# A change to a kernel

A Trainium2 kernel in raw Bass. Each change is traced through the code before it is run; then its result is given, and at the end why.

## The inputs

From the reference program:

~~~python
kernel_name = 'mk_decoder_postln_d1_seqx_r8_3b9038'
~~~

The reference program's inputs, by name, type and shape:

~~~text
x: float32 [4, 256, 256]
itok_BxS_13_99985: int32 [4, 256]
ctx_2048: float32 [4, 256, 256]
L0_attn_Wq: float32 [64, 256]
L0_attn_Wk: float32 [64, 256]
L0_attn_Wv: float32 [256, 256]
L0_attn_Wo: float32 [256, 256]
L0_ffn_Wr: float32 [256, 4]
L0_ffn_br: float32 [4]
L0_ffn_Wg: float32 [4, 256, 1024]
L0_ffn_Wu: float32 [4, 256, 1024]
L0_ffn_Wd: float32 [4, 1024, 256]
~~~

## The kernel

This version passes the check below. Parts that the changes do not touch are left out, as marked.

~~~python
from contextlib import ExitStack
import numpy as np
import concourse.bass as bass
from concourse import mybir
ALU = mybir.AluOpType
ACT = mybir.ActivationFunctionType
AX = mybir.AxisListType
F32 = mybir.dt.float32
F32R = mybir.dt.float32r
BF16 = mybir.dt.bfloat16
I32 = mybir.dt.int32
P = 128
D = 256
DK = D // P
BATCH, SEQ = 4, 256
TOKENS = BATCH * SEQ
CHUNKS = TOKENS // P
RANK = 64
E = 4
VOCAB = 12500
PER_EXPERT = VOCAB // E
F = 1024
NQ = 4
FQ = F // NQ
T = (TOKENS + E * (P - 1)) // P
EPS = 1e-5
FAR = float(1 << 20)
LOG, TOK, ROW = D, D + E, 264
XL = D + E
QKW = DK * 2 * RANK
REGION = TOKENS
BLOCKS2 = E * (REGION // P) + 1
PIECE = 512
GU = DK * 2 * FQ
CHUNK = GU + (FQ // P) * D
SLOTS = 3
CW = E + D + E
EARLY = 3
LATE = T - EARLY
SORTED = BATCH - 1
ROUTED = 7
WHOLE1 = -(-(TOKENS - E * (P - 1)) // P)
BLOCKS = E * CHUNKS
GROUPS = [(0, 3), (3, 5), (5, 7), (7, 9), (9, 11)]
ADDED_BY_PE = (T - 2, T - 1)
GROUP_OF = {t: n for n, (a, b) in enumerate(GROUPS) for t in range(a, b)}
GROUP_ENDING = {b - 1: n for n, (a, b) in enumerate(GROUPS)}
def route_kernel(nc, aw, xT_in, x_in, ids_in, wr_in, br_in, ctx_in, ctxn_in, wffn_in, out):
    scr1 = nc.dram_tensor("x1_sorted", (T * P, ROW), F32).ap()
    scr2 = nc.dram_tensor("x2_sorted", (BLOCKS2 * P, ROW), F32).ap()
    with ExitStack() as ctx:
        def sb(name, shape, dt=F32):
            return ctx.enter_context(nc.sbuf_tensor(name, shape, dt))
        def sem(name):
            return ctx.enter_context(nc.semaphore(name))
        w_hi = sb("w_hi", [P, 2 * E * CHUNK], F32R)
        w_lo = sb("w_lo", [P, 2 * E * CHUNK], F32R)
# ... lines 58 to 61 left out
        rows = sb("rows", [P, T, ROW])
        buf = sb("buf", [P, T, ROW])
        gate = sb("gate", [P, 2, FQ])
        hid = sb("hid", [P, 2, FQ])
        ones_f = sb("ones_f", [P, P])
# ... lines 67 to 75 left out
        ident = sb("ident", [P, P])
# ... lines 77 to 90 left out
        mhalf = sb("mhalf", [P, T])
# ... lines 92 to 114 left out
        past = sb("past", [P, T, E - 1])
        expert = sb("expert", [P, T])
        off1 = sb("off1", [P, T], I32)
        off2 = sb("off2", [P, T], I32)
        row2 = sb("row2", [P, T], I32)
        outidx = sb("outidx", [P, T], I32)
        negmax = sb("negmax", [P, 2, 2])
        esum = sb("esum", [P, 2, 2])
        rinv = sb("rinv", [P, 2, 2])
        stats = sb("stats", [P, 2, 6])
        mv = sb("mv", [P, 2, 2, 2])
        rstd = sb("rstd", [P, 2, 2])
        lmax = sb("lmax", [P, T])
        lw = sb("lw", [P, T, E + 1])
        lwmax = sb("lwmax", [P, T])
        lexp = sb("lexp", [P, T, E])
        lsum = sb("lsum", [P, T])
        topw = sb("topw", [P, T])
        reach = rows[:, T - 3, 0:CHUNKS * BLOCKS].rearrange("p (c j) -> p c j", c=CHUNKS)
        has_slot = rows[:, T - 2:T, :].rearrange("p t c -> p (t c)")[:, 0:T * BLOCKS].rearrange("p (t j) -> p t j", t=T)
        cut = [0]
        def carve(n):
            cut[0] += n
            return arena[:, cut[0] - n:cut[0]]
        xT = carve(DK * TOKENS).rearrange("p (k n) -> p k n", k=DK)
        awt = carve(DK * (2 * RANK + 2 * D))
        wqk = awt[:, 0:DK * 2 * RANK].rearrange("p (k n) -> p k n", k=DK)
        wv = awt[:, 256:256 + DK * D].rearrange("p (k n) -> p k n", k=DK)
        woT = awt[:, 768:768 + DK * D].rearrange("p (k n) -> p k n", k=DK)
        wvo = carve(DK * D).rearrange("p (k n) -> p k n", k=DK)
        zt = carve(2 * 2 * D).rearrange("p (b c d) -> p b c d", b=2, c=2)
        at = carve(2 * 2 * SEQ).rearrange("p (b i j) -> p b i j", b=2, i=2)
        aT = carve(2 * 2 * SEQ).rearrange("p (b j i) -> p b j i", b=2, j=2)
        qk = carve(2 * 2 * SEQ).rearrange("p (b w i) -> p b w i", b=2, w=2)[0:RANK]
        mT = qk[0:E].rearrange("p b w i -> p b (w i)")
        acc = arena[:, 0:T * D].rearrange("p (t d) -> p t d", t=T)
        is_slot = arena[:, T * D:T * D + T * BLOCKS].rearrange("p (t j) -> p t j", t=T)
        HALF = E * CHUNK
        CTXN, CTX = E * DK * D, E * DK * CW
        phase2 = w_hi[:, HALF + CTXN:HALF + CTXN + CTX + 4 * D].bitcast(F32)
        ctx_f = phase2[:, 0:CTX]
        ctx4 = ctx_f.rearrange("p (e k n) -> p e k n", e=E, k=DK)
        x1T = [phase2[:, CTX + i * D:CTX + (i + 1) * D] for i in range(2)]
        h1T = [phase2[:, CTX + (2 + i) * D:CTX + (3 + i) * D] for i in range(2)]
        ctxn = w_hi[:, HALF:HALF + CTXN].bitcast(F32).rearrange("p (e k f) -> p e k f", e=E, k=DK)
        def x2s(t, part):
            o = t * 2 * D + part * D
            return xr[:, o:o + D]
        bank = [ctx.enter_context(nc.psum_tensor(f"bank{i}", [P, 512], F32)) for i in range(8)]
# ... lines 164 to 170 left out
        fA, fH, fY = [bank[1], bank[5]], [bank[2], bank[6]], [bank[3], bank[4]]
# ... lines 172 to 184 left out
        negmax_ready, o_read = sem("negmax_ready"), sem("o_read")
        var_ready, rstd_ready, row_ready = sem("var_ready"), sem("rstd_ready"), sem("row_ready")
        split_hi, split_lo, split_lo_dve = sem("split_hi"), sem("split_lo"), sem("split_lo_dve")
        dve_step = sem("dve_step")
        x_done, xhi_done, xlo_done, g_done = (sem(n) for n in ("x_done", "xhi_done", "xlo_done", "g_done"))
        silu_done, h_done, ht_done, hhi_done, hlo_done = (
            sem(n) for n in ("silu_done", "h_done", "ht_done", "hhi_done", "hlo_done"))
        y_done, y_read = sem("y_done"), sem("y_read")
        d_ctxn = sem("d_ctxn")
        br_done, wrc_ready, m_done, router = (
            sem(n) for n in ("br_done", "wrc_ready", "m_done", "router"))
        mT_done, mT_copied = sem("mT_done"), sem("mT_copied")
        aggr_ready, x1_copied, h1_copied = sem("aggr_ready"), sem("x1_copied"), sem("h1_copied")
        aggr2_ready, rstd2_ready = sem("aggr2_ready"), sem("rstd2_ready")
        pool_step, valid_step, valid_ready = sem("pool_step"), sem("valid_step"), sem("valid_ready")
        y_evicted = sem("y_evicted")
        nrs_ready, shift2_ready = sem("nrs_ready"), sem("shift2_ready")
        x2_ready, nmr_ready = sem("x2_ready"), sem("nmr_ready")
        mask_ready, r_done, slot_ready = (sem(n) for n in ("mask_ready", "r_done", "slot_ready"))
        tables, row_table = sem("tables"), sem("row_table")
        lexp_done, topw_ready = sem("lexp_done"), sem("topw_ready")
        out_ready = sem("out_ready")
        LN1, LN3 = 0, CHUNKS
        PIECES = CHUNK // PIECE
        LO_BY_DVE = range(4, 12)
        def wait_los(eng, end):
            by_dve = sum(k < end for k in LO_BY_DVE)
            if by_dve:
                eng.wait_ge(split_lo_dve, by_dve)
            if end > by_dve:
                eng.wait_ge(split_lo, end - by_dve)
        def piece_list(n):
            got = []
            for i in range(PIECES):
                q, e = divmod(n, E)
                o = ((q % 2) * E + e) * CHUNK + i * PIECE
                got.append((stage[:, n % SLOTS, i * PIECE:(i + 1) * PIECE], w_hi[:, o:o + PIECE], w_lo[:, o:o + PIECE]))
            return got
        all_pieces = [(n, i) + p for n in range(NQ * E) for i, p in enumerate(piece_list(n))]
        Q_PIECES = E * PIECES
        ACT_SPLITS = [2, 1, 3, 2, 2, 2]
        POOL_SPLITS = [4, 0, 0, 0, 0]
        assert sum(ACT_SPLITS) == sum(POOL_SPLITS) + len(LO_BY_DVE) == Q_PIECES
        share = [0, 1, 1, 2, 1, 2, 1, 2, 1, 1, 0]
        assert sum(share) == Q_PIECES and len(share) == T
        def quarter_pieces(q, t):
            a = q * Q_PIECES + sum(share[:t])
            return range(a, a + share[t])
        CONSTS = 23
        items = [(q, t) for q in range(NQ) for t in range(T)]
        block = ctx.enter_context(nc.Block())
        @block.sync
        def _(sp):
            xT_rows = xT_in.rearrange("p (k n) -> p k n", k=DK)
            def load_chunk(n):
                if n >= SLOTS:
                    wait_los(sp, (n - SLOTS + 1) * PIECES)
                sp.dma_start(stage[:, n % SLOTS, :], wffn_in[n]).then_inc(d_chunk[n % SLOTS], 16)
            sp.dma_start(awt[:, 0:QKW], aw[:, 0:QKW]).then_inc(d_aqk, 16)
            sp.dma_start(xT[:, :, 0:SEQ], xT_rows[:, :, 0:SEQ]).then_inc(d_xT0, 16)
            sp.dma_start(awt[:, QKW:], aw[:, QKW:]).then_inc(d_avo, 16)
            sp.dma_start(xT[:, :, SEQ:], xT_rows[:, :, SEQ:]).then_inc(d_xT, 16)
            load_chunk(0)
            sp.dma_start(buf[:, 0:CHUNKS, 0:D], x_in.rearrange("p (c d) -> p c d", c=CHUNKS)).then_inc(d_x, 16)
            sp.wait_ge(pad_ready, 1)
            sp.dma_start(scr1[WHOLE1 * P:T * P, :].rearrange("(p r) c -> p r c", p=P),
                         padrow[:].unsqueeze(1).broadcast_to([P, T - WHOLE1, ROW])).then_inc(d_init1, 16)
            load_chunk(1)
            sp.dma_start(ctxn, ctxn_in.rearrange("p (e k f) -> p e k f", e=E, k=DK)).then_inc(d_ctxn, 16)
            load_chunk(2)
            sp.dma_start(ctx4[:, :, :, E:E + D], ctx_in.rearrange("p (e k d) -> p e k d", e=E, k=DK)).then_inc(d_ctx, 16)
            load_chunk(3)
            pads2 = scr2.rearrange("(p r) c -> p r c", p=P)
            HALF2 = BLOCKS2 // 2
            sp.dma_start(pads2[:, 0:HALF2, :], padrow[:].unsqueeze(1).broadcast_to([P, HALF2, ROW])).then_inc(d_init2, 16)
            def sorted_rows(t):
                sp.dma_start(rows[:, t, :], scr1[t * P:(t + 1) * P, :]).then_inc(d_rows[t], 16)
            sp.wait_ge(d_scat1[0], 16 * 2 * SORTED)
            for t in range(EARLY):
                sorted_rows(t)
            sp.wait_ge(d_scat1[1], 16 * (CHUNKS - 2 * SORTED))
            for t in range(EARLY, T):
                sorted_rows(t)
            sp.dma_start(pads2[:, HALF2:BLOCKS2, :],
                         padrow[:].unsqueeze(1).broadcast_to([P, BLOCKS2 - HALF2, ROW])).then_inc(d_init2, 16)
            for n in range(E, E + SLOTS):
                load_chunk(n)
            def first_row(t):
                return sp.value_load(row2[0:1, t:t + 1], min_val=0, max_val=(BLOCKS2 - 1) * P)
            def routed_row(t, r):
                sp.dma_start(rows[:, t, :], scr2[bass.ds(r, P), :]).then_inc(d_rows[t], 16)
            sp.wait_ge(row_table, 1)
            r = [first_row(t) for t in range(EARLY)]
            sp.wait_ge(d_scat2[0], 16 * ROUTED)
            for t in range(EARLY):
                routed_row(t, r[t])
            sp.wait_ge(row_table, 2)
            r = {t: first_row(t) for t in range(EARLY, EARLY + 2)}
            sp.wait_ge(d_scat2[1], 16 * (T - ROUTED))
            for t in range(EARLY, T):
                if t not in r:
                    r[t] = first_row(t)
                routed_row(t, r[t])
            for n in range(E + SLOTS, NQ * E):
                load_chunk(n)
            sp.wait_ge(d_out, 16 * T)
        @block.gpsimd
        def _(pool):
            def const(ins):
                ins.then_inc(consts, 1)
                const.n += 1
# ... lines 296 to 324 left out
            const(g.memset(base8[:, :, E:E + 1], FAR / P))
            pool.wait_ge(consts, const.n)
            g.memset(padrow[:, TOK:TOK + 1], FAR).then_inc(pad_ready, 1)
            const(g.affine_select(out=ident[:], in_=ident[:], compare_op=ALU.is_equal, fill=0.0, base=0,
# ... lines 329 to 334 left out
            def split(k):
                _, _, src, hi, lo = all_pieces[k]
                pool.wait_ge(split_hi, k + 1)
                g.tensor_tensor(out=lo, in0=src, in1=hi.bitcast(F32), op=ALU.subtract).then_inc(split_lo, 1)
            def root(n, buf, i):
                pool.wait_ge(var_ready, n + 1)
                g.tensor_tensor(out=rstd[:, buf, i:i + 1], in0=mv[:, buf, i, 1:2], in1=mhalf[:, 0:1],
                                op=ALU.pow).then_inc(rstd_ready, 1)
            def scatter1(c):
                pool.wait_ge(row_ready, c + 1)
                g.indirect_dma_start(out=scr1, out_offset=bass.IndirectOffsetOnAxis(ap=slot1[:, c:c + 1], axis=0),
                                     in_=buf[:, c, :], in_offset=None, bounds_check=T * P - 1,
                                     oob_is_err=False).then_inc(d_scat1[c // (2 * SORTED)], 16)
            done = 0
            for _ in range(POOL_SPLITS[0]):
                split(done)
                done += 1
            pool.wait_ge(route1, 1)
            pool.wait_ge(d_init1, 16)
            for b in range(BATCH):
                for i in range(2):
# ... lines 356 to 363 left out
            def validity():
                for t in range(T):
                    pool.wait_ge(d_rows[t], 16)
                g.tensor_copy(buf[:, :, TOK], rows[:, :, TOK]).then_inc(valid_step, 1)
                g.tensor_scalar(out=valid[:], in0=rows[:, :, TOK], scalar1=float(TOKENS), scalar2=None,
                                op0=ALU.is_lt).then_inc(valid_step, 1)
                pool.wait_ge(valid_step, 2)
                g.tensor_tensor(out=prio2[:], in0=prio[:].unsqueeze(1).broadcast_to([P, T, E]),
                                in1=valid[:].unsqueeze(2).broadcast_to([P, T, E]), op=ALU.mult).then_inc(valid_ready, 1)
            def root2(n):
                a, b = GROUPS[n]
                pool.wait_ge(aggr2_ready, n + 1)
                g.tensor_scalar(out=ve2[:, a:b], in0=mv2[:, a:b, 1], scalar1=EPS, scalar2=None,
                                op0=ALU.add).then_inc(pool_step, 1)
                pool.wait_ge(pool_step, n + 1)
                g.tensor_tensor(out=rstd2[:, a:b], in0=ve2[:, a:b], in1=mhalf[:, a:b],
                                op=ALU.pow).then_inc(rstd2_ready, 1)
            def scatter2(t):
                pool.wait_ge(slot_ready, GROUP_OF[t] + 1)
                pool.wait_ge(x2_ready, t + 1)
                g.indirect_dma_start(out=scr2, out_offset=bass.IndirectOffsetOnAxis(ap=slot2[:, t:t + 1], axis=0),
                                     in_=buf[:, t, :], in_offset=None, bounds_check=E * REGION - 1,
                                     oob_is_err=False).then_inc(d_scat2[t // ROUTED], 16)
            validity()
            root2(0)
            root2(1)
            pool.wait_ge(d_init2, 32)
            for t in range(0, 3):
                scatter2(t)
            root2(2)
            for t in range(3, ROUTED):
                scatter2(t)
            root2(3)
            root2(4)
            for t in range(ROUTED, T):
                scatter2(t)
            for q in range(NQ):
                for t in range(T):
                    if q < NQ - 1:
                        for k in quarter_pieces(q + 1, t):
                            split(k)
            root(LN3, 0, 0)
            for t in range(T):
                if t + 1 < T:
                    root(LN3 + t + 1, (t + 1) % 2, 0)
                pool.wait_ge(out_ready, t + 1)
                g.indirect_dma_start(out=out, out_offset=bass.IndirectOffsetOnAxis(ap=outidx[:, t:t + 1], axis=0),
                                     in_=buf[:, t, 0:D], in_offset=None, bounds_check=TOKENS - 1,
                                     oob_is_err=False).then_inc(d_out, 16)
        @block.tensor
        def _(pe):
            mm, tr = nc.tensor.matmul, nc.tensor.transpose
            def split_mm(dst, xhi, xlo, whi, wlo, start, stop):
                mm(dst, xhi, whi, start=start, stop=False)
                mm(dst, xhi, wlo, start=False, stop=False)
                return mm(dst, xlo, whi, start=False, stop=stop)
            idle_rhs = ones[:].unsqueeze(1).broadcast_to([P, 4, P])
            def idle_products(n):
                for _ in range(n):
                    mm(bank[2][:, :].rearrange("p (a b) -> p a b", a=4), ones[:], idle_rhs, start=True, stop=True)
            def qk_of(b):
                if b >= 1:
                    pe.wait_ge(qk_copied, 2 * b)
                for k in range(DK):
                    last = mm(pQK[:, 0:SEQ], wqk[:, k, :], xT[:, k, b * SEQ:(b + 1) * SEQ],
                              start=k == 0, stop=k == DK - 1)
                last.then_inc(qk_done, 1)
            pe.wait_ge(consts, CONSTS)
# ... lines 432 to 436 left out
            for d in range(DK):
                for k in range(DK):
                    last = mm(pW[:, d * D:(d + 1) * D], wv[:, k, d * P:(d + 1) * P], woT[:, k, :],
                              start=k == 0, stop=k == DK - 1)
            last.then_inc(wvo_done, 1)
# ... lines 442 to 446 left out
            mm(pR1[:, 64:64 + E], ones[:], m1cum[:, CHUNKS, :], start=True, stop=True)
            mm(pR1[:, 72:72 + E], ones[:], m1cum[:, 2 * SORTED, :], start=True, stop=True).then_inc(r1_done, 1)
            pe.wait_ge(d_wr, 32)
            for k in range(DK):
                mm(pWrSum, ones_f[:], wr[:, k, :], start=k == 0, stop=k == DK - 1)
            mm(pBr, one_row[:], br[:], start=True, stop=True).then_inc(br_done, 1)
            offs = {}
            def ctx_off(t):
                offs[t] = pe.value_load(off1[0:1, t:t + 1], min_val=0, max_val=(E - 1) * DK * CW)
                return offs[t]
# ... lines 457 to 475 left out
            def z_of(b):
                pe.wait_ge(wvo_copied, 1)
                if b >= 1:
                    pe.wait_ge(z_copied, b)
                for i in range(2):
                    for k in range(DK):
                        o = b * SEQ + i * P
                        last = mm(pZ[:, i * D:(i + 1) * D], xT[:, k, o:o + P], wvo[:, k, :],
                                  start=k == 0, stop=k == DK - 1)
                last.then_inc(z_done, 1)
            def scores(b):
                pe.wait_ge(qk_copied, 2 * (b + 1))
                if b >= 2:
                    pe.wait_ge(exp_done, 2 * (b - 1))
                for i in range(2):
                    last = mm(pS[b % 2][:, i * SEQ:(i + 1) * SEQ], qk[:, b % 2, 0, i * P:(i + 1) * P],
                              qk[:, b % 2, 1, :], start=True, stop=True)
                last.then_inc(s_done, 1)
            def turn(b):
                pe.wait_ge(exp_done, 2 * (b + 1))
                if b >= 1:
                    pe.wait_ge(aT_copied, b)
                for j in range(2):
                    for i in range(2):
                        last = tr(pT[:, j * SEQ + i * P:j * SEQ + (i + 1) * P],
                                  at[:, b % 2, i, j * P:(j + 1) * P], ident[:])
                last.then_inc(t_done, 1)
            def mix(b):
                pe.wait_ge(aT_copied, b + 1)
                pe.wait_ge(z_copied, b + 1)
                pe.wait_ge(wrc_ready, 1)
                for i in range(2):
                    if b >= 1:
                        pe.wait_ge(o_read, 2 * (b - 1) + i + 1)
                    for j in range(2):
                        last = mm(pO[i][:, 0:D], aT[:, b % 2, j, i * P:(i + 1) * P],
                                  zt[:, b % 2, j, :], start=j == 0, stop=j == 1)
                    last.then_inc(o_done, 1)
# ... lines 514 to 528 left out
            def tx(t):
                pe.wait_ge(d_rows[t], 16)
                if t >= 2:
                    pe.wait_ge(x1_copied, t - 1)
                for k in range(DK):
                    last = tr(pX[t % 2][:, k * P:(k + 1) * P], rows[:, t, k * P:(k + 1) * P], ident[:])
                last.then_inc(x_done, 1)
            def up(t):
                off = offs[t]
                pe.wait_ge(x1_copied, t + 1)
                if t >= 2:
                    pe.wait_ge(h_done, t - 1)
                for k in range(DK):
                    last = mm(pG[t % 2][:, 0:E + D], x1T[t % 2][:, k * P:(k + 1) * P], ctx_f[:, bass.ds(off + k * CW, E + D)],
                              start=k == 0, stop=k == DK - 1)
                last.then_inc(g_done, 1)
                if t + 1 < T:
                    ctx_off(t + 1)
            def th(t):
                pe.wait_ge(h_done, t + 1)
                if t >= 1:
                    pe.wait_ge(h1_copied, t)
                for k in range(DK):
                    last = tr(pH[:, k * P:(k + 1) * P], hid[:, t % 2, k * P:(k + 1) * P], ident[:])
                last.then_inc(ht_done, 1)
            def down(t):
                if t >= 2:
                    pe.wait_ge(y_read, t - 1)
                if t in ADDED_BY_PE:
                    pe.wait_ge(silu_done, t + 1)
# ... lines 559 to 561 left out
                for k in range(DK):
                    last = mm(pY[t % 2][:, 0:D + E], h1T[t % 2][:, k * P:(k + 1) * P],
                              ctx_f[:, bass.ds(off + (k * CW + E), D + E)],
                              start=k == 0 and t not in ADDED_BY_PE, stop=k == DK - 1)
                last.then_inc(y_done, 1)
            def rank(n):
                a, b = GROUPS[n]
                pe.wait_ge(mask_ready, n + 1)
                mm(pR[:, a:b, :], below[:], m2[:, a:b, :], start=False, stop=False, skip_group_check=True)
                for s in range(a, b):
                    end = T + 2 if s < ROUTED else T + 1
                    last = mm(pR[:, s + 1:end, :], ones[:], m2[:, s:s + 1, :].broadcast_to([P, end - s - 1, E + 1]),
                              start=False, stop=s == T - 1, skip_group_check=True)
                last.then_inc(r_done, 1)
# ... lines 576 to 602 left out
            def ftx(t):
                pe.wait_ge(d_rows[t], 32)
                if t >= 2:
                    pe.wait_ge(xlo_done, t - 1)
                for k in range(DK):
                    last = tr(fX[t % 2][:, k * P:(k + 1) * P], rows[:, t, k * P:(k + 1) * P], ident[:])
                last.then_inc(x_done, 1)
            def w_off(j):
                t = items[j][1]
                offs[j] = pe.value_load(off2[0:1, t:t + 1], min_val=0, max_val=(E - 1) * CHUNK)
                return offs[j]
            def fup(j):
                q, t = items[j]
                off = w_off(j)
                if t == 0:
                    wait_los(pe, (q + 1) * Q_PIECES)
                if q == 0:
                    pe.wait_ge(xlo_done, t + 1)
                if j >= 2:
                    pe.wait_ge(h_done, T + j - 1)
                for k in range(DK):
                    w = bass.ds(off + ((q % 2) * E * CHUNK + k * 2 * FQ), 2 * FQ)
                    last = split_mm(fA[j % 2][:, :], x2s(t, 0)[:, k * P:(k + 1) * P], x2s(t, 1)[:, k * P:(k + 1) * P],
                                    w_hi[:, w], w_lo[:, w], k == 0, k == DK - 1)
                last.then_inc(g_done, 1)
            def fth(j):
                pe.wait_ge(h_done, T + j + 1)
                if j >= 2:
                    pe.wait_ge(hlo_done, j - 1)
                for k in range(FQ // P):
                    last = tr(fH[j % 2][:, k * P:(k + 1) * P], hid[:, (T + j) % 2, k * P:(k + 1) * P], ident[:])
                last.then_inc(ht_done, 1)
            def fdown(j):
                q, t = items[j]
                pe.wait_ge(hlo_done, j + 1)
                if j >= 2:
                    pe.wait_ge(y_read, T + j - 1)
                b = j % 2
                off = offs.pop(j)
                for k in range(FQ // P):
                    w = bass.ds(off + ((q % 2) * E * CHUNK + GU + k * D), D)
                    last = split_mm(fY[j % 2][:, 0:D], hT[:, b, 0, k * P:(k + 1) * P], hT[:, b, 1, k * P:(k + 1) * P],
                                    w_hi[:, w], w_lo[:, w], k == 0, k == FQ // P - 1)
                last.then_inc(y_done, 1)
            pe.wait_ge(tables, 2)
            ftx(0)
            rank(4)
            for i in range(len(items) + 2):
                if i == EARLY:
                    fth(i - 1)
                    fdown(i - 2)
                    pe.wait_ge(tables, 3)
                    ftx(i)
                    ftx(i + 1)
                    fup(i)
                else:
                    if i + 1 < T and i + 1 != EARLY:
                        ftx(i + 1)
                    if i == 0:
                        idle_products(3)
                    if i < len(items):
                        fup(i)
                    if 1 <= i <= len(items):
                        fth(i - 1)
                    if i >= 2:
                        fdown(i - 2)
        @block.scalar
        def _(act):
# ... lines 671 to 674 left out
            def copy_qk(b):
                act.wait_ge(qk_done, b + 1)
                if b >= 2:
                    act.wait_ge(s_done, b - 1)
                for w in range(2):
                    a(qk[:, b % 2, w, :], pQK[w * RANK:(w + 1) * RANK, 0:SEQ], ACT.Copy).then_inc(qk_copied, 1)
            def copy_z(b):
                act.wait_ge(z_done, b + 1)
                if b >= 2:
                    act.wait_ge(o_done, 2 * (b - 1))
                a(zt[:, b % 2, :, :].rearrange("p c d -> p (c d)"), pZ[:, :], ACT.Copy).then_inc(z_copied, 1)
            def exps(b):
                act.wait_ge(negmax_ready, b + 1)
                if b >= 2:
                    act.wait_ge(t_done, b - 1)
                for i in range(2):
                    a(at[:, b % 2, i, :], pS[b % 2][:, i * SEQ:(i + 1) * SEQ], ACT.Exp, bias=negmax[:, b % 2, i:i + 1],
                      accum_out=esum[:, b % 2, i:i + 1]).then_inc(exp_done, 1)
            def split(k):
                n, _, src, hi, _ = all_pieces[k]
                act.wait_ge(d_chunk[n % SLOTS], 16 * (n // SLOTS + 1))
                if n >= E:
                    act.wait_ge(y_done, T + (n // E - 1) * T)
                a(hi, src, ACT.Copy).then_inc(split_hi, 1)
            act.wait_ge(consts, CONSTS)
            a(gate[:, 0, 0:1], ones_f[:, 0:1], ACT.Exp)
            done = [0]
            def splits(n):
                for _ in range(n):
                    split(done[0])
                    done[0] += 1
# ... lines 706 to 726 left out
            act.wait_ge(wrc_ready, 1)
            a(ctx4[:, :, :, 0:E], wrc[:].unsqueeze(1).broadcast_to([P, E, DK, E]), ACT.Copy).then_inc(router, 1)
            for h in range(E // 2):
                act.wait_ge(mT_done, h + 1)
# ... lines 731 to 733 left out
            def x1copy(t):
                act.wait_ge(x_done, t + 1)
                if t >= 2:
                    act.wait_ge(g_done, t - 1)
                a(x1T[t % 2], pX[t % 2][:, 0:D], ACT.Copy).then_inc(x1_copied, 1)
            def silu(t):
                act.wait_ge(g_done, t + 1)
                if t >= 2:
                    act.wait_ge(h_done, t - 1)
                a(rows[:, t, LOG:LOG + E], pG[t % 2][:, 0:E], ACT.Copy)
                a(gate[:, t % 2, :], pG[t % 2][:, E:E + D], ACT.Silu).then_inc(silu_done, 1)
            def h1copy(t):
                act.wait_ge(ht_done, t + 1)
                if t >= 2:
                    act.wait_ge(y_done, t - 1)
                a(h1T[t % 2], pH[:, 0:D], ACT.Copy).then_inc(h1_copied, 1)
            def norm2(t):
                act.wait_ge(shift2_ready, t + 1)
                a(buf[:, t, 0:D], buf[:, t, 0:D], ACT.Identity, bias=nmr2[:, t:t + 1],
                  scale=rstd2[:, t:t + 1]).then_inc(x2_ready, 1)
            def shift2(n):
                s, e = GROUPS[n]
                act.wait_ge(rstd2_ready, n + 1)
                a(nrs2[:, s:e], rstd2[:, s:e], ACT.Copy, scale=-1.0).then_inc(nrs_ready, 1)
                act.wait_ge(nrs_ready, n + 1)
                for t in range(s, e):
                    a(nmr2[:, t:t + 1], mv2[:, t, 0:1], ACT.Identity, scale=nrs2[:, t:t + 1]).then_inc(shift2_ready, 1)
            def evict(t):
                act.wait_ge(y_done, t + 1)
                a(buf[:, t, 0:XL], pY[t % 2][:, 0:XL], ACT.Copy).then_inc(y_evicted, 1)
            SHIFT_AT = {6: 0, 9: 1, 10: 2}
            NORMS_AT = {7: (0, 1), 8: (2,), 9: (3, 4), 10: (5, 6)}
# ... lines 766 to 785 left out
            def fxhi(t):
                act.wait_ge(x_done, T + t + 1)
                a(x2s(t, 0), fX[t % 2][:, 0:D], ACT.Copy).then_inc(xhi_done, 1)
            def fsilu(j):
                act.wait_ge(g_done, T + j + 1)
                act.wait_ge(h_done, T + j - 1)
                a(gate[:, (T + j) % 2, :], fA[j % 2][:, 0:FQ], ACT.Silu).then_inc(silu_done, 1)
            def fhhi(j):
                act.wait_ge(ht_done, T + j + 1)
                act.wait_ge(y_done, T + j - 1)
                a(hT[:, j % 2, 0, :], fH[j % 2][:, 0:FQ], ACT.Copy).then_inc(hhi_done, 1)
            def norm_row(t):
                act.wait_ge(nmr_ready, t + 1)
                a(buf[:, t, 0:D], buf[:, t, 0:D], ACT.Identity, bias=nmr[:, t % 2:t % 2 + 1],
                  scale=rstd[:, t % 2, 0:1]).then_inc(out_ready, 1)
            fxhi(0)
            for i in range(len(items) + 4):
                if i == EARLY:
                    fhhi(i - 1)
                    fxhi(i)
                    fxhi(i + 1)
                    fsilu(i)
                else:
                    if i + 1 < T and i + 1 != EARLY:
                        fxhi(i + 1)
                    if i < len(items):
                        fsilu(i)
                    if 1 <= i <= len(items):
                        fhhi(i - 1)
                t = i - 4 - (len(items) - T)
                if t >= 0:
                    norm_row(t)
                if i < len(items):
                    q, t = items[i]
                    if q + 1 < NQ:
                        for k in quarter_pieces(q + 1, t):
                            split(k)
                if i == T:
                    a(lexp[:], rows[:, :, LOG:LOG + E], ACT.Exp).then_inc(lexp_done, 1)
        @block.vector
        def _(dve):
            v = nc.vector
            steps = [0]
            def step(ins):
                steps[0] += 1
                ins.then_inc(dve_step, 1)
                dve.wait_ge(dve_step, steps[0])
            def per_block(counts):
                return counts.unsqueeze(2).broadcast_to([P, E, CHUNKS])
            def by_expert(row):
                return row.rearrange("p (e c) -> p e c", e=E)
            def running(out, flags):
                step(v.tensor_tensor_scan(out=out, data0=ones32[:, 0:flags.shape[1]], data1=flags, initial=0.0,
                                          op0=ALU.mult, op1=ALU.add))
            def early_flags(counts):
                step(v.tensor_tensor(out=by_expert(whole[:]), in0=per_block(counts), in1=ends[:], op=ALU.is_ge))
                running(nth[:], whole[:])
            def early_chosen():
                step(v.scalar_tensor_tensor(out=flags[:, 0, :], in0=nth[:], scalar=float(EARLY), in1=whole[:],
                                            op0=ALU.is_le, op1=ALU.mult))
            step(v.memset(m1cum[:], 0.0))
            for e in range(1, E):
# ... lines 848 to 857 left out
            for c in range(CHUNKS):
                v.tensor_tensor(out=m1cum[:, c + 1, :], in0=m1cum[:, c, :], in1=m1[:, c, :],
                                op=ALU.add).then_inc(m1_ready, 1)
                dve.wait_ge(m1_ready, c + 1)
            dve.wait_ge(wvo_done, 1)
# ... lines 863 to 865 left out
            v.scalar_tensor_tensor(out=wrc[:], in0=pWrSum.unsqueeze(1).broadcast_to([P, DK, E]), scalar=-1.0 / D,
                                   in1=wr[:], op0=ALU.mult, op1=ALU.add).then_inc(wrc_ready, 1)
            def maxes(b):
                dve.wait_ge(s_done, b + 1)
                v.tensor_reduce(out=negmax[:, b % 2, :], in_=pS[b % 2][:, :].rearrange("p (i j) -> p i j", i=2),
                                axis=AX.X, op=ALU.max, negate=True).then_inc(negmax_ready, 1)
            dve.wait_ge(consts, CONSTS)
            dve.wait_ge(r1_done, 1)
# ... lines 874 to 889 left out
            v.scalar_tensor_tensor(out=off1[:], in0=expert[:], scalar=float(DK * CW), in1=ones_f[:, 0:T],
                                   op0=ALU.mult, op1=ALU.mult).then_inc(tables, 1)
            maxes(1)
            step(v.scalar_tensor_tensor(out=shift[:, 1:BLOCKS + 1], in0=slot_of[:], scalar=float(P),
# ... lines 894 to 903 left out
            step(v.tensor_reduce(out=moved[:], in_=reach, axis=AX.X, op=ALU.add))
            v.tensor_tensor(out=slot1[:], in0=key1[:], in1=moved[:], op=ALU.add).then_inc(route1, 1)
            def inverse_sums(b):
                dve.wait_ge(exp_done, 2 * (b + 1))
                step(v.reciprocal(rinv[:, b % 2, :], esum[:, b % 2, :]))
            def variance_eps(buf, i):
                return v.scalar_tensor_tensor(out=mv[:, buf, i, 1:2], in0=mv[:, buf, i, 1:2], scalar=EPS,
                                              in1=ones_f[:, 0:1], op0=ALU.add, op1=ALU.mult)
            def row_moments(b, i):
                c = 2 * b + i
                row = buf[:, c, 0:D]
                dve.wait_ge(o_done, c + 1)
                v.scalar_tensor_tensor(out=row, in0=pO[i][:, 0:D], scalar=rinv[:, b % 2, i:i + 1],
                                       in1=row, op0=ALU.mult, op1=ALU.add).then_inc(o_read, 1)
                dve.wait_ge(o_read, c + 1)
                step(v.bn_stats(stats[:, i, :], row))
                step(v.bn_aggr(mv[:, b % 2, i, :], stats[:, i, :]))
                variance_eps(b % 2, i).then_inc(var_ready, 1)
            def row_norm(b, i):
                dve.wait_ge(rstd_ready, LN1 + 2 * b + i + 1)
                row = buf[:, 2 * b + i, 0:D]
                v.scalar_tensor_tensor(out=row, in0=row, scalar=mv[:, b % 2, i, 0:1],
                                       in1=rstd[:, b % 2, i:i + 1].broadcast_to([P, D]),
                                       op0=ALU.subtract, op1=ALU.mult).then_inc(row_ready, 1)
            dve.wait_ge(d_x, 16)
            for b in range(BATCH):
# ... lines 930 to 936 left out
            def hidden(t):
                dve.wait_ge(silu_done, t + 1)
                if t >= 2:
                    dve.wait_ge(ht_done, t - 1)
                v.tensor_tensor(out=hid[:, t % 2, :], in0=pG[t % 2][:, E:E + D], in1=gate[:, t % 2, :],
                                op=ALU.mult).then_inc(h_done, 1)
            def residual(t):
                if t in ADDED_BY_PE:
                    dve.wait_ge(y_evicted, t - ADDED_BY_PE[0] + 1)
                    v.bn_stats(stats[:, t % 2, :], buf[:, t, 0:D]).then_inc(y_read, 1)
                    dve.wait_ge(y_read, t + 1)
                else:
                    dve.wait_ge(y_done, t + 1)
                    v.tensor_tensor(out=buf[:, t, 0:XL], in0=pY[t % 2][:, 0:XL], in1=rows[:, t, 0:XL],
                                    op=ALU.add).then_inc(y_read, 1)
                    dve.wait_ge(y_read, t + 1)
                    step(v.bn_stats(stats[:, t % 2, :], buf[:, t, 0:D]))
                last = v.bn_aggr(mv2[:, t, :], stats[:, t % 2, :])
# ... lines 955 to 976 left out
            def place(n):
                a, b = GROUPS[n]
                dve.wait_ge(mask_ready, n + 1)
                dve.wait_ge(r_done, n + 1)
                step(v.tensor_tensor(out=pos2[:, a:b, :], in0=pR[:, a:b, :], in1=m2[:, a:b, :], op=ALU.mult))
                with nc.allow_low_precision(reason="row numbers below 2^21, exact in the sum's fp32"):
                    v.tensor_reduce(out=slot2[:, a:b], in_=pos2[:, a:b, :], axis=AX.X, op=ALU.add).then_inc(slot_ready, 1)
            def row_tables(a, b):
                w = b - a
                step(v.tensor_tensor(out=is_slot[:, a:b, :], in0=nth[:].unsqueeze(1).broadcast_to([P, w, BLOCKS]),
                                     in1=tile_no[:, 0:w].unsqueeze(2).broadcast_to([P, w, BLOCKS]), op=ALU.is_le))
                step(v.tensor_reduce(out=block_no[:, a:b], in_=is_slot[:, a:b, :], axis=AX.X, op=ALU.add))
                v.scalar_tensor_tensor(out=row2[:, a:b], in0=block_no[:, a:b], scalar=float(P), in1=ones_f[:, 0:w],
                                       op0=ALU.mult, op1=ALU.mult).then_inc(row_table, 1)
                step(v.tensor_tensor(out=past[:, a:b, :], in0=block_no[:, a:b].unsqueeze(2).broadcast_to([P, w, E - 1]),
                                     in1=expert_from[:].unsqueeze(1).broadcast_to([P, w, E - 1]), op=ALU.is_ge))
                step(v.tensor_reduce(out=expert[:, a:b], in_=past[:, a:b, :], axis=AX.X, op=ALU.add))
                v.scalar_tensor_tensor(out=off2[:, a:b], in0=expert[:, a:b], scalar=float(CHUNK), in1=ones_f[:, 0:w],
                                       op0=ALU.mult, op1=ALU.mult).then_inc(tables, 1)
            def early_tables():
                dve.wait_ge(r_done, GROUP_OF[ROUTED - 1] + 1)
                early_flags(pR[:, T + 1, 0:E])
                row_tables(0, EARLY)
                early_chosen()
            def late_tables():
                step(v.tensor_tensor(out=by_expert(whole[:]), in0=per_block(pR[:, T, 0:E]), in1=begins[:], op=ALU.is_gt))
                step(v.tensor_tensor(out=whole[:], in0=whole[:], in1=flags[:, 0, :], op=ALU.subtract))
                running(nth[:], whole[:])
                row_tables(EARLY, T)
            def fxlo(t):
                dve.wait_ge(xhi_done, t + 1)
                v.tensor_tensor(out=x2s(t, 1), in0=fX[t % 2][:, 0:D], in1=x2s(t, 0).bitcast(F32),
                                op=ALU.subtract).then_inc(xlo_done, 1)
            for k in LO_BY_DVE:
                _, _, src, hi, lo = all_pieces[k]
                dve.wait_ge(split_hi, k + 1)
                v.tensor_tensor(out=lo, in0=src, in1=hi.bitcast(F32), op=ALU.subtract).then_inc(split_lo_dve, 1)
            for i in range(T):
                hidden(i)
# ... lines 1016 to 1041 left out
            late_tables()
            def fhidden(j):
                dve.wait_ge(silu_done, T + j + 1)
                dve.wait_ge(ht_done, T + j - 1)
                v.tensor_tensor(out=hid[:, (T + j) % 2, :], in0=fA[j % 2][:, FQ:2 * FQ], in1=gate[:, (T + j) % 2, :],
                                op=ALU.mult).then_inc(h_done, 1)
            def fhlo(j):
                dve.wait_ge(hhi_done, j + 1)
                v.tensor_tensor(out=hT[:, j % 2, 1, :], in0=fH[j % 2][:, 0:FQ],
                                in1=hT[:, j % 2, 0, :].bitcast(F32), op=ALU.subtract).then_inc(hlo_done, 1)
            def fsum(j):
                q, t = items[j]
                dve.wait_ge(y_done, T + j + 1)
                if q == 0:
                    v.tensor_copy(acc[:, t, :], fY[j % 2][:, 0:D]).then_inc(y_read, 1)
                elif q < NQ - 1:
                    v.tensor_tensor(out=acc[:, t, :], in0=fY[j % 2][:, 0:D], in1=acc[:, t, :],
                                    op=ALU.add).then_inc(y_read, 1)
                if q == NQ - 2:
                    dve.wait_ge(y_read, T + j + 1)
                    step(v.scalar_tensor_tensor(out=acc[:, t, :], in0=acc[:, t, :], scalar=topw[:, t:t + 1],
                                                in1=rows[:, t, 0:D], op0=ALU.mult, op1=ALU.add))
            def gates():
                dve.wait_ge(lexp_done, 1)
                step(v.reduce_sum(lsum[:], lexp[:], AX.X))
                step(v.reciprocal(topw[:], lsum[:]))
                step(v.tensor_copy(outidx[:], rows[:, :, TOK]))
            def finish(t):
                dve.wait_ge(y_done, T + len(items) - T + t + 1)
                r = buf[:, t, 0:D]
                v.scalar_tensor_tensor(out=r, in0=fY[(len(items) - T + t) % 2][:, 0:D], scalar=topw[:, t:t + 1],
                                       in1=acc[:, t, :], op0=ALU.mult, op1=ALU.add).then_inc(y_read, 1)
                dve.wait_ge(y_read, len(items) + t + 1)
                step(v.bn_stats(stats[:, t % 2, :], r))
                step(v.bn_aggr(mv[:, t % 2, 0, :], stats[:, t % 2, :]))
                variance_eps(t % 2, 0).then_inc(var_ready, 1)
            def finish_norm(t):
                dve.wait_ge(rstd_ready, LN3 + t + 1)
                if t >= 2:
                    dve.wait_ge(out_ready, t - 1)
                v.scalar_tensor_tensor(out=nmr[:, t % 2:t % 2 + 1], in0=mv[:, t % 2, 0, 0:1], scalar=-1.0,
                                       in1=rstd[:, t % 2, 0:1], op0=ALU.mult, op1=ALU.mult).then_inc(nmr_ready, 1)
            for i in range(len(items) + 3):
                if i == EARLY:
                    fhlo(i - 1)
                    fxlo(i)
                    fxlo(i + 1)
                    fhidden(i)
                else:
                    if 1 <= i and i + 1 < T and i + 1 != EARLY:
                        fxlo(i + 1)
                    if i < len(items):
                        fhidden(i)
                    if 1 <= i <= len(items):
                        fhlo(i - 1)
                if 2 <= i <= len(items) + 1 - T:
                    fsum(i - 2)
                if i == T + 1:
                    gates()
                if i - 2 >= 3 * T and i - 2 < len(items):
                    finish(i - 2 - 3 * T)
                if i - 3 >= 3 * T:
                    finish_norm(i - 3 - 3 * T)
def kernel(**inputs):
    import concourse.bacc as bacc
    from concourse.bass_utils import run_bass_kernel_spmd
    def rows_first(a, k):
        n = a.shape[-1]
        return np.ascontiguousarray(a.reshape(k, P, n).transpose(1, 0, 2).reshape(P, k * n))
    x = np.asarray(inputs["x"]).reshape(TOKENS, D)
    wq, wk = np.asarray(inputs["L0_attn_Wq"]), np.asarray(inputs["L0_attn_Wk"])
    wv, wo = np.asarray(inputs["L0_attn_Wv"]), np.asarray(inputs["L0_attn_Wo"])
    ctx = np.asarray(inputs["ctx_2048"])
    wg, wu, wd = (np.asarray(inputs[f"L0_ffn_W{c}"]) for c in "gud")
    aw = np.concatenate([rows_first(np.concatenate([wq, wk], 0).T, DK), rows_first(wv, DK), rows_first(wo.T, DK)], 1)
    ctxT = np.concatenate([rows_first(ctx[e].T, DK) for e in range(E)], 1)
    chunks = []
    for q in range(NQ):
        f = slice(q * FQ, (q + 1) * FQ)
        for e in range(E):
            gu = rows_first(np.concatenate([wg[e][:, f], wu[e][:, f]], 1), DK)
            chunks.append(np.concatenate([gu, rows_first(wd[e][f, :], FQ // P)], 1))
    arrays = {
        "in_attn_w": np.ascontiguousarray(aw),
        "in_xT": rows_first(x.T, DK),
        "in_x_tok": rows_first(x, CHUNKS),
        "in_ids": np.ascontiguousarray(np.asarray(inputs["itok_BxS_13_99985"]).reshape(CHUNKS, P).T),
        "in_wr": rows_first(np.asarray(inputs["L0_ffn_Wr"]), DK),
        "in_br": np.ascontiguousarray(np.asarray(inputs["L0_ffn_br"]).reshape(1, E)),
        "in_ctxT": np.ascontiguousarray(ctxT),
        "in_ctx": np.concatenate([rows_first(ctx[e], DK) for e in range(E)], 1),
        "in_w_ffn": np.ascontiguousarray(np.stack(chunks)),
    }
    nc = bacc.Bacc("TRN2", target_bir_lowering=False, num_devices=1)
    args = [nc.dram_tensor(n, a.shape, mybir.dt.from_np(a.dtype), kind="ExternalInput").ap() for n, a in arrays.items()]
    out = nc.dram_tensor("out_tokens", (TOKENS, D), F32, kind="ExternalOutput").ap()
    route_kernel(nc, *args, out)
    got = run_bass_kernel_spmd(nc, [arrays], core_ids=[0]).results[0]["out_tokens"]
    return got.reshape(BATCH, SEQ, D)
~~~

## The check

Each version is built for the chip and then run in the instruction-level simulator with its race detector on. The run must end, and the outputs must be finite and agree with the reference within bounds. A version can fail by a data race, a semaphore race, a deadlock, NaN or inf, wrong values, a read of memory that it has not written, or a refusal by the build. The simulator fills memory that was never written with NaN and refuses most reads of bytes that still belong to an earlier tile. The race detector takes semaphore waits and drains, with what follows from them, as order. Queue order serves between TensorE's matmuls and transposes, except in the row-tile case below; on another engine it does not order a compute instruction's write after an earlier compute instruction's read, whatever the distance. It also counts as data races, when nothing orders them, two engines on one PSUM bank and 32-partition quadrant, reads included; two matmuls from different row tiles of one tiling mode into one bank and quadrant; and two Pool instructions in which different Q7 cores both read or both write the same 16 partitions, the cores being counted from each operand's start partition. A wait on an engine's compute instruction covers its earlier compute instructions. Most reads of SBUF or PSUM bytes last written under another tensor's name are refused, padding included.

## Change 1, to the kernel above

~~~diff
--- before.py
+++ after.py
@@ -130,6 +130,7 @@
         lexp = sb("lexp", [P, T, E])
         lsum = sb("lsum", [P, T])
         topw = sb("topw", [P, T])
+        eps_last = sb("eps_last", [P, 1])
         reach = rows[:, T - 3, 0:CHUNKS * BLOCKS].rearrange("p (c j) -> p c j", c=CHUNKS)
         has_slot = rows[:, T - 2:T, :].rearrange("p t c -> p (t c)")[:, 0:T * BLOCKS].rearrange("p (t j) -> p t j", t=T)
         cut = [0]
@@ -203,7 +204,7 @@
         mask_ready, r_done, slot_ready = (sem(n) for n in ("mask_ready", "r_done", "slot_ready"))
         tables, row_table = sem("tables"), sem("row_table")
         lexp_done, topw_ready = sem("lexp_done"), sem("topw_ready")
-        out_ready = sem("out_ready")
+        out_ready, last_added = sem("out_ready"), sem("last_added")
         LN1, LN3 = 0, CHUNKS
         PIECES = CHUNK // PIECE
         LO_BY_DVE = range(4, 12)
@@ -232,6 +233,7 @@
             return range(a, a + share[t])
         CONSTS = 23
         items = [(q, t) for q in range(NQ) for t in range(T)]
+        LAST, ITEM_LAST = T - 1, NQ * T - 1
         block = ctx.enter_context(nc.Block())
         @block.sync
         def _(sp):
@@ -402,14 +404,23 @@
                     if q < NQ - 1:
                         for k in quarter_pieces(q + 1, t):
                             split(k)
-            root(LN3, 0, 0)
-            for t in range(T):
-                if t + 1 < T:
-                    root(LN3 + t + 1, (t + 1) % 2, 0)
+            def root_of(t):
+                root(LN3 + t, t % 2, 0)
+            def last_roots():
+                pool.wait_ge(var_ready, LN3 + T)
+                g.tensor_tensor(out=rstd[:, :, 0], in0=mv[:, :, 0, 1], in1=mhalf[:, 0:2], op=ALU.pow).then_inc(rstd_ready, 1)
+            def store(t):
                 pool.wait_ge(out_ready, t + 1)
                 g.indirect_dma_start(out=out, out_offset=bass.IndirectOffsetOnAxis(ap=outidx[:, t:t + 1], axis=0),
                                      in_=buf[:, t, 0:D], in_offset=None, bounds_check=TOKENS - 1,
                                      oob_is_err=False).then_inc(d_out, 16)
+            root_of(0)
+            for t in range(T - 3):
+                root_of(t + 1)
+                store(t)
+            last_roots()
+            for t in range(T - 3, T):
+                store(t)
         @block.tensor
         def _(pe):
             mm, tr = nc.tensor.matmul, nc.tensor.transpose
@@ -634,15 +645,18 @@
                 last.then_inc(ht_done, 1)
             def fdown(j):
                 q, t = items[j]
-                pe.wait_ge(hlo_done, j + 1)
                 if j >= 2:
                     pe.wait_ge(y_read, T + j - 1)
                 b = j % 2
                 off = offs.pop(j)
+                if j == ITEM_LAST:
+                    pe.wait_ge(last_added, 1)
+                    mm(fY[j % 2][:, 0:D], ident[:], acc[:, LAST, :], start=True, stop=False)
+                pe.wait_ge(hlo_done, j + 1)
                 for k in range(FQ // P):
                     w = bass.ds(off + ((q % 2) * E * CHUNK + GU + k * D), D)
                     last = split_mm(fY[j % 2][:, 0:D], hT[:, b, 0, k * P:(k + 1) * P], hT[:, b, 1, k * P:(k + 1) * P],
-                                    w_hi[:, w], w_lo[:, w], k == 0, k == FQ // P - 1)
+                                    w_hi[:, w], w_lo[:, w], k == 0 and j != ITEM_LAST, k == FQ // P - 1)
                 last.then_inc(y_done, 1)
             pe.wait_ge(tables, 2)
             ftx(0)
@@ -813,7 +827,7 @@
                     if 1 <= i <= len(items):
                         fhhi(i - 1)
                 t = i - 4 - (len(items) - T)
-                if t >= 0:
+                if 0 <= t < T - 2:
                     norm_row(t)
                 if i < len(items):
                     q, t = items[i]
@@ -1057,7 +1071,11 @@
                 elif q < NQ - 1:
                     v.tensor_tensor(out=acc[:, t, :], in0=fY[j % 2][:, 0:D], in1=acc[:, t, :],
                                     op=ALU.add).then_inc(y_read, 1)
-                if q == NQ - 2:
+                if q == NQ - 2 and t == LAST:
+                    dve.wait_ge(y_read, T + j + 1)
+                    v.scalar_tensor_tensor(out=acc[:, t, :], in0=rows[:, t, 0:D], scalar=lsum[:, t:t + 1],
+                                           in1=acc[:, t, :], op0=ALU.mult, op1=ALU.add).then_inc(last_added, 1)
+                elif q == NQ - 2:
                     dve.wait_ge(y_read, T + j + 1)
                     step(v.scalar_tensor_tensor(out=acc[:, t, :], in0=acc[:, t, :], scalar=topw[:, t:t + 1],
                                                 in1=rows[:, t, 0:D], op0=ALU.mult, op1=ALU.add))
@@ -1065,23 +1083,37 @@
                 dve.wait_ge(lexp_done, 1)
                 step(v.reduce_sum(lsum[:], lexp[:], AX.X))
                 step(v.reciprocal(topw[:], lsum[:]))
+                step(v.scalar_tensor_tensor(out=eps_last[:], in0=lsum[:, LAST:T], scalar=EPS, in1=lsum[:, LAST:T],
+                                            op0=ALU.mult, op1=ALU.mult))
                 step(v.tensor_copy(outidx[:], rows[:, :, TOK]))
-            def finish(t):
+            def finish_sum(t):
                 dve.wait_ge(y_done, T + len(items) - T + t + 1)
                 r = buf[:, t, 0:D]
                 v.scalar_tensor_tensor(out=r, in0=fY[(len(items) - T + t) % 2][:, 0:D], scalar=topw[:, t:t + 1],
                                        in1=acc[:, t, :], op0=ALU.mult, op1=ALU.add).then_inc(y_read, 1)
+            def finish_moments(t):
                 dve.wait_ge(y_read, len(items) + t + 1)
-                step(v.bn_stats(stats[:, t % 2, :], r))
+                step(v.bn_stats(stats[:, t % 2, :], buf[:, t, 0:D]))
                 step(v.bn_aggr(mv[:, t % 2, 0, :], stats[:, t % 2, :]))
                 variance_eps(t % 2, 0).then_inc(var_ready, 1)
+            def finish_last():
+                dve.wait_ge(y_done, T + len(items))
+                step(v.bn_stats(stats[:, LAST % 2, :], fY[ITEM_LAST % 2][:, 0:D]))
+                step(v.bn_aggr(mv[:, LAST % 2, 0, :], stats[:, LAST % 2, :]))
+                v.scalar_tensor_tensor(out=mv[:, LAST % 2, 0, 1:2], in0=mv[:, LAST % 2, 0, 1:2], scalar=eps_last[:],
+                                       in1=ones_f[:, 0:1], op0=ALU.add, op1=ALU.mult).then_inc(var_ready, 1)
+            def norm_direct(t):
+                r = fY[ITEM_LAST % 2][:, 0:D] if t == LAST else buf[:, t, 0:D]
+                v.scalar_tensor_tensor(out=buf[:, t, 0:D], in0=r, scalar=mv[:, t % 2, 0, 0:1],
+                                       in1=rstd[:, t % 2, 0:1].broadcast_to([P, D]),
+                                       op0=ALU.subtract, op1=ALU.mult).then_inc(out_ready, 1)
             def finish_norm(t):
                 dve.wait_ge(rstd_ready, LN3 + t + 1)
                 if t >= 2:
                     dve.wait_ge(out_ready, t - 1)
                 v.scalar_tensor_tensor(out=nmr[:, t % 2:t % 2 + 1], in0=mv[:, t % 2, 0, 0:1], scalar=-1.0,
                                        in1=rstd[:, t % 2, 0:1], op0=ALU.mult, op1=ALU.mult).then_inc(nmr_ready, 1)
-            for i in range(len(items) + 3):
+            for i in range(len(items) + 1):
                 if i == EARLY:
                     fhlo(i - 1)
                     fxlo(i)
@@ -1092,16 +1124,30 @@
                         fxlo(i + 1)
                     if i < len(items):
                         fhidden(i)
+                    if i == len(items):
+                        finish_sum(T - 3)
                     if 1 <= i <= len(items):
                         fhlo(i - 1)
                 if 2 <= i <= len(items) + 1 - T:
                     fsum(i - 2)
                 if i == T + 1:
                     gates()
-                if i - 2 >= 3 * T and i - 2 < len(items):
-                    finish(i - 2 - 3 * T)
-                if i - 3 >= 3 * T:
-                    finish_norm(i - 3 - 3 * T)
+                t = i - 2 - 3 * T
+                if 0 <= t < T - 3:
+                    finish_sum(t)
+                    finish_moments(t)
+                if 0 <= t - 1 < T - 4:
+                    finish_norm(t - 1)
+            finish_norm(T - 4)
+            finish_moments(T - 3)
+            finish_sum(T - 2)
+            finish_moments(T - 2)
+            finish_norm(T - 3)
+            finish_last()
+            dve.wait_ge(rstd_ready, LN3 + T - 1)
+            dve.wait_ge(out_ready, T - 2)
+            norm_direct(T - 2)
+            norm_direct(T - 1)
 def kernel(**inputs):
     import concourse.bacc as bacc
     from concourse.bass_utils import run_bass_kernel_spmd
~~~

### Trace

1. Hunks in order:
- SBUF gains `eps_last` [P,1], 4 bytes per partition.
- Semaphore `last_added` is new. `LAST, ITEM_LAST` = 10, 43 (T = 1532 // 128 = 11, 44 items).
- Pool tail: roots and stores are regrouped; `last_roots` writes `rstd[:, :, 0]` in one instruction.
- PE `fdown`: the `hlo_done` wait moves down; item 43 starts with an `ident` x `acc[:, 10, :]` product.
- ACT: `norm_row` runs only for t < 9.
- DVE: `fsum` has a branch for t = 10; `gates` writes `eps_last`; `finish` is split, and `finish_last` and `norm_direct` are new; the loop is shortened to 45 trips with a written-out tail.

2. `eps_last`: `scalar_tensor_tensor(out=eps_last[:], in0=lsum[:, LAST:T], scalar=EPS, in1=lsum[:, LAST:T]...)` follows `step(v.reduce_sum(lsum...))` and a step on `reciprocal`, so its input has landed. It is itself stepped at i = 12, long before `finish_last`. The value is EPS·lsum².

3. Is the scaled arithmetic right? For row 10, `acc` = acc + rows·lsum, where `topw` = 1/lsum. The final sum is then lsum times the true one. Its variance scales by lsum², as does eps, so (r − mean)·rstd is unchanged. The `fsum` branch is reached at item 32 (q = 2, t = 10), and the last `fsum` is at i = 34, so j = 32 is included. `gates` at i = 12 precedes it. The values hold.

4. PE item 43: `pe.wait_ge(last_added, 1)` precedes the read of `acc`. `fY[1]` is bank[4]. Its previous use is item 41, read by `finish_sum(8)`. `y_read` reaches 11 + 33 = 44 before the finishes, so `finish_sum(8)` gives 53. `pe.wait_ge(y_read, T + j - 1)` is 11 + 42 = 53. This closes the overwrite. The seeding product has `start=True` and the later ones `start=False`, so the bits are cleared once and then added to, as the Trainium skill's "PSUM — Partial Sum Buffer" describes. The seed enters through PE rather than a DVE write.

5. Does the tail deadlock? At i = 44 DVE does `finish_sum(8)` before `fhlo(43)`. It waits `y_done` 11 + 33 + 9 = 53, given by `fdown(41)`, issued at PE i = 43. `fdown(42)` needs `y_read` 52, from `finish_sum(7)` at DVE i = 42, and `hlo_done` 43, from DVE i = 43. `fdown(43)` needs 53 and `hlo_done` 44, both at i = 44. `finish_sum(9)` waits 54, given by `fdown(42)`. `finish_last` waits 55, given by `fdown(43)`. No cycle is present.

6. Counts of the tail. `var_ready`: 8 from LN1, then rows 0..10, total 19; `last_roots` waits 8 + 11 = 19. `rstd_ready`: 8 + nine single roots = 17, then one combined increment to 18; DVE waits `LN3 + T - 1` = 18. `out_ready`: ACT gives 9 (rows 0..8), DVE waits 9 and then adds two, so stores 9 and 10 meet 10 and 11. The two writers of `out_ready` are ordered by that wait.

7. `mv` slots. `finish_moments(8)` writes slot 0: `root_of(6)` was waited on by `finish_norm(6)`. `finish_moments(9)` writes slot 1 after `finish_norm(7)`, which waits `rstd_ready` 16. `finish_last` writes slot 0 after `finish_norm(8)`, which waits 17. DVE's own read of `mv` in `finish_norm(8)` is covered by the step on the following `bn_stats`. Those slots close.

8. `rstd` slots. The combined root writes both: slot 1 for row 9 and slot 0 for row 10. Who last reads each? Slot 1: ACT `norm_row(7)` with `scale=rstd[:, t % 2, 0:1]`. Pool's loop ended with `store(7)`, which waits `out_ready` 8, so that reader is finished. Slot 0: ACT `norm_row(8)`, 8 % 2 = 0, giving `out_ready` 9. It runs at ACT i = 45 (45 − 4 − 33 = 8).

9. Does anything put `norm_row(8)` before `last_roots`? Pool's own highest `out_ready` wait before it is 8; the wait for 9 is in `store(8)`, issued after. The other gate is `pool.wait_ge(var_ready, LN3 + T)`, 19, coming from `finish_last`. DVE's path to it: `finish_norm(8)` waits `rstd_ready` 17 and `out_ready` 7, increments `nmr_ready` to 9, then `finish_last` waits `y_done` 55. DVE's `dve.wait_ge(out_ready, T - 2)`, 9, sits after the wait for `rstd_ready` 18, hence after the root.

10. Can PE or ACT supply the order indirectly? `y_done` 55 needs `hlo_done` 44, which needs `fhhi(43)` at ACT i = 44, one trip before `norm_row(8)`. ACT does nothing after `norm_row(8)` that signals anyone; `out_ready` 9 is its sole mark. So no path exists from its read of `rstd[:, 0, 0:1]` to Pool's write of the same bytes.

11. In the earlier form Pool issued `root` for row 10 after the store of row 8, whose wait was `out_ready` 9. The regrouping drops exactly that order. In time, ACT probably reads first, since `nmr_ready` 9 is issued before three DVE instructions and a Pool start. A detector that accepts only semaphore waits and drains, with what follows from them, still sees the pair unordered.

12. Remaining: `norm_direct(9)` reads and writes `buf[:, 9]` in place, after stepped moments; `norm_direct(10)` reads bank[4] after PE finished, and no other engine uses that bank then. Partly omitted lines do not lie in this tail.

13. Weighed: arithmetic, counts and PSUM use hold. The one fault is the unordered pair ACT `norm_row(8)` read against Pool `last_roots` write on `rstd` slot 0, present on every schedule. The forecast is a data race.

Verdict before the run: it fails with a data race (chance of passing: 4 in 100).

### Result

The version failed with a data race.

~~~text
RaceCondition: Single-core race (core 0)
WRITE(rstd) without proper synchronization with prior op READ(rstd) which is Activation instruction #263, but this WRITE is only synchronized with Activation instructions through #262.
Prior Instruction I-4637 : ACT Activation wait:S[nmr_ready]>=9 out=[dt.float32@buf_set+2112:[[2904, 128], [1, 256]]] in=[dt.float32@buf_set+2112:[[2904, 128], [1, 256]], dt.float32@nmr_set:[[2, 128], [1, 1]], dt.float32@rstd_set:[[4, 128], [1, 1]], 0] func=ActivationFunctionType.Identity  update:S[out_ready]++1
Current Instruction I-575 :  PL TensorTensor wait:S[var_ready]>=19 out=[dt.float32@rstd_set:[[4, 128], [2, 2]]] in=[dt.float32@mv_set+1:[[8, 128], [4, 2]], dt.float32@mhalf_set:[[11, 128], [1, 2]]] op=AluOpType.pow  update:S[rstd_ready]++1
~~~

## Trying a fix

Steps 8 to 10 found it: I-4637, waiting `nmr_ready` 9, is `norm_row(8)`, Activation #263; I-575, waiting `var_ready` 19, is `last_roots`, ordered only through #262. Pool needs `out_ready` 9 before that write; a wait in `last_roots` keeps the combined root.

~~~diff
--- before.py
+++ after.py
@@ -408,4 +408,5 @@
                 root(LN3 + t, t % 2, 0)
             def last_roots():
+                pool.wait_ge(out_ready, T - 2)
                 pool.wait_ge(var_ready, LN3 + T)
                 g.tensor_tensor(out=rstd[:, :, 0], in0=mv[:, :, 0, 1], in1=mhalf[:, 0:2], op=ALU.pow).then_inc(rstd_ready, 1)
~~~

`out_ready` 9 can only come from `norm_row(8)`, because DVE adds 10 and 11 after `rstd_ready` 18, which follows the root. `norm_row(8)` needs `nmr_ready` 9, issued before `finish_last`, so no cycle arises. Slot 1's reader is covered too. No count or space changes. The remaining risk is a second fault hidden by this one, such as a bound or an order resting on lines left out; the printed tail shows none. Chance of passing: 90 in 100.

The patched version passed the check.

The run confirms that the missing `out_ready` order was the fault and that the added wait makes no deadlock; the patched version was not run on a chip. The patch cures the fault and keeps the merged root. It gives up the overlap of `last_roots` with `norm_row(8)`. Writing the root to `rstd[:, :, 1]`, unused in the tail, and reading it there in `norm_direct` is another place to mend, not run.

## Why change 1 failed

The rule is the check's: between engines only waits and drains, with what follows from them, are order, so a slot may be written again only once waits, direct or through a third engine, put its last reader on each other engine before the write. In the passing kernel the root of row 10 followed the store of row 8, whose wait covered that reader.

The Trainium skill, "Trainium Architecture — The Big Picture", calls unsynced concurrent access to the same memory a real hazard. On a chip, a late `norm_row(8)` would scale row 8 by row 10's root. Whether timing ever allows that is not run.

The trace in hindsight. The forecast was right, by the true cause. Steps 8 to 11 decided it, and they hold. The patched version passes with the PE seed, the `eps_last` scaling and the tail counts of steps 2 to 6 unchanged, so the check raises nothing against them. Step 11's "ACT probably reads first" stays a timing guess, not run.

To carry over. When per-row instructions on a two-slot buffer are merged and issued ahead of stores, list for each slot the last reader on each other engine, and find the wait, direct or through a third engine, that covers it before the new write; here the dropped order was a store's wait for `out_ready` 9.
